# A change to a kernel

A Trainium2 kernel in raw Bass. Each change is traced through the code before it is run; then its result is given, and at the end why.

## The inputs

From the reference program:

~~~python
kernel_name = 'mk_rec_standalone_d1_rec_r8_f56a24'
_drawn_inputs = setup_inputs
def setup_inputs(seed: int=0):
    np.random.seed(seed)
    _w = jnp.asarray
    def _rec_inputs():
        import jax
        import jax.numpy as jnp
        _rk = jax.random.key(seed)
        r_users = jax.random.randint(jax.random.fold_in(_rk, 1), (1024,), 19, 49991, jnp.int32)
        return r_users
    r_users = _rec_inputs()
    def _L0_rec_setup():
        import jax, jax.numpy as jnp
        import numpy as np
        NUM_USERS = 6250
        NUM_ITEMS = 12500
        N_NODES = NUM_USERS + NUM_ITEMS
        NNZ = 250000
        LATENT = 64
        MINI = 16
        N_LAYERS = 3
        BATCH = 1024
        def _propagate(all_emb, rows, cols, vals):
            acc = all_emb
            x = all_emb
            for _ in range(N_LAYERS):
                x = jax.ops.segment_sum(vals[:, None] * x[cols], rows, num_segments=N_NODES)
                acc = acc + x
            return acc / (N_LAYERS + 1)
        def _upsample_nearest(x):
            idx = jnp.arange(LATENT) * MINI // LATENT
            return x[:, idx]
        key = jax.random.key(seed)
        ks = jax.random.split(key, 10)
        return {'emb_user': 0.1 * jax.random.normal(ks[0], (NUM_USERS, LATENT), jnp.float32), 'emb_item': 0.1 * jax.random.normal(ks[1], (NUM_ITEMS, LATENT), jnp.float32), 'bias_user': jnp.zeros((NUM_USERS, 1), jnp.float32), 'bias_item': jnp.zeros((NUM_ITEMS, 1), jnp.float32), 'mm_emb_user': 0.1 * jax.random.normal(ks[2], (NUM_USERS, MINI), jnp.float32), 'mm_emb_item': 0.1 * jax.random.normal(ks[3], (NUM_ITEMS, MINI), jnp.float32), 'graph_vals': jax.random.uniform(ks[4], (NNZ,), jnp.float32) / 32.0, 'users': jax.random.randint(ks[5], (BATCH,), 0, NUM_USERS, jnp.int32), 'graph_rows': jax.random.randint(ks[6], (NNZ,), 0, N_NODES, jnp.int32), 'graph_cols': jax.random.randint(ks[7], (NNZ,), 0, N_NODES, jnp.int32)}
    _L0_rec_all = _L0_rec_setup()
    _L0_rec_in = {k: v for k, v in _L0_rec_all.items() if k in ('emb_user', 'emb_item', 'bias_user', 'bias_item', 'mm_emb_user', 'mm_emb_item', 'graph_vals', 'graph_rows', 'graph_cols')}
    del _L0_rec_all
    return {'r_users': r_users, 'L0_rec_emb_user': _L0_rec_in['emb_user'], 'L0_rec_emb_item': _L0_rec_in['emb_item'], 'L0_rec_bias_user': _L0_rec_in['bias_user'], 'L0_rec_bias_item': _L0_rec_in['bias_item'], 'L0_rec_mm_emb_user': _L0_rec_in['mm_emb_user'], 'L0_rec_mm_emb_item': _L0_rec_in['mm_emb_item'], 'L0_rec_graph_vals': _L0_rec_in['graph_vals'], 'L0_rec_graph_rows': _L0_rec_in['graph_rows'], 'L0_rec_graph_cols': _L0_rec_in['graph_cols']}
def setup_inputs(seed=0):
    import zlib
    import numpy as np
    out = dict(_drawn_inputs(seed))
    spreads = {'L0_rec_bias_user': (0.0, 0.44), 'L0_rec_bias_item': (0.0, 0.1)}
    factors = {'L0_rec_emb_user': 8.0,
     'L0_rec_emb_item': 8.0,
     'L0_rec_mm_emb_user': 8.0,
     'L0_rec_mm_emb_item': 8.0,
     'L0_rec_graph_vals': 8.0}
    for name, (base, spread) in spreads.items():
        noise = np.random.default_rng([zlib.crc32(name.encode()), seed]).standard_normal(out[name].shape)
        drawn = base * np.exp(spread * noise) if base else spread * noise
        out[name] = jnp.asarray(drawn.astype(out[name].dtype))
    for name, factor in factors.items():
        out[name] = (out[name] * factor).astype(out[name].dtype)
    return out
~~~

## The kernel

This version passes the check below. Parts that the changes do not touch are left out, as marked.

~~~python
import itertools
from contextlib import ExitStack
import concourse.bass as bass
from concourse import mybir
FP32 = mybir.dt.float32
BF16 = mybir.dt.bfloat16
I32 = mybir.dt.int32
U16 = mybir.dt.uint16
U8 = mybir.dt.uint8
ALU = mybir.AluOpType
ACT = mybir.ActivationFunctionType
AX = mybir.AxisListType
P = 128
USERS, ITEMS, F, MINI = 6250, 12500, 64, 16
# ... lines 15 to 18 left out
TILES = -(-NODES // P)
# ... lines 20 to 22 left out
T = 1960
LAST_E = NNZ - (P - 1) * T
EVEN_P = (P - 1) // 16 * 16
# ... lines 26 to 32 stand in the diff
PAD = BLOCK - 1
PER_SUPER = PAD * (RUNS - 1) + CHUNK - 1
REAL = -(-(NNZ + SUPERS * PER_SUPER) // CHUNK)
DUMMIES = REAL * CHUNK - NNZ
EXTRA = DUMMIES - SUPERS * PER_SUPER
# ... lines 38 to 40 left out
MWIDE = 16 * ROWS_M
CHUNKS_M = 4 * ROWS_M
SKIP = CHUNKS_M - REAL
CH0 = SKIP // 4 * 4
CHUNKS = CHUNKS_M - CH0
BODIES = CHUNKS // 16
# ... lines 47 to 54 stand in the diff
B_LEN = (HALF - B_FIRST) * WIDE
assert CH0 % 4 == 0 and REST == 4 and 0 < B_EDGE < WIDE
OFFSET = (SKIP - CH0) * P
# ... lines 58 to 65 left out
UNITS = -(-(MOST_BLOCKS + TILES * UB) // UB)
IU = 8
ITERS = -(-UNITS // IU)
ITERS += ITERS % 2
# ... lines 70 to 76 stand in the diff
ROW = PARTS * BLOCK * F // 2 + BLOCK // 2
HROW = ROW // 2
assert POSTS % P == 0 and (POSTS // P) % 4 == 0
# ... lines 80 to 86 left out
PLACE_ONE = {9: 0, 10: 1, 0: 2, 1: 3, 2: 4, 3: 5, 4: 6, 5: 7, 6: 8, 7: 9, 8: 10}
PLACE_TWO = {16: 0, 17: 1, 11: 2, 12: 3, 13: 4, 14: 5, 15: 6, 9: 7, 10: 8, 7: 9, 8: 10}
# ... lines 89 to 106 left out
SIDE = ITEMS // 2
# ... lines 108 to 110 left out
GROUPS = [(q, min(q + 4, SIDE_TURNS)) for q in range(0, SIDE_TURNS, 4)]
# ... lines 112 to 114 left out
SPLIT = 21
SPLITS = TILES // SPLIT
assert SPLITS * SPLIT == TILES
XT = PARTS * F
# ... lines 119 to 121 left out
def build(nc, users, emb_u, emb_i, bias_u, bias_i, mm_u, mm_i, vals, rows, cols, out):
    lanes_d = nc.dram_tensor("lanes_d", [1, CHUNKS_M * CHUNK], BF16)
# ... lines 124 to 134 left out
    posts_flat = posts.rearrange("r w -> (r w)")
    with ExitStack() as ctx:
        def sb(name, shape, dt):
# ... lines 138 to 144 stand in the diff
        new3 = new[:, :].rearrange("p (t f) -> p t f", f=F)
        total3 = total[:, :].rearrange("p (t f) -> p t f", f=F)
        xparts = store[:, :].bitcast(BF16).rearrange("p (t x f) -> p t x f", x=PARTS, f=F)
        xflat = store[:, :].bitcast(BF16)
        keys = [store[:, b * MWIDE:(b + 1) * MWIDE] for b in range(2)]
# ... lines 150 to 153 left out
        cols_i = total[:, T:2 * T].bitcast(I32)
# ... lines 155 to 159 left out
        bits_a = ring[:, 2400:2400 + T].bitcast(I32)
        bits_b = ring[:, 4400:4400 + T].bitcast(I32)
# ... lines 162 to 166 left out
        edge_i = ring[0:1, 9800:9800 + EXTRA].bitcast(I32)
# ... lines 168 to 174 left out
        each, run_f, key_f = (table(1300 + a * 960, PER_SUPER) for a in range(3))
        key_n = table(4200, PER_SUPER).bitcast(I32)
# ... lines 177 to 195 left out
        bits_m = total[:, 0:MWIDE].bitcast(I32)
        lanes_b = total[:, MWIDE:MWIDE + MWIDE // 2].bitcast(BF16)
        vals_m = sb("vals_m", [P, CHUNKS, BLOCK], FP32)
        signs = vals_m[:, 0:7 * P // BLOCK, :].rearrange("p c b -> p (c b)")
        diagonals = vals_m[:, 7 * P // BLOCK:14 * P // BLOCK, :].rearrange("p c b -> p (c b)")
        lanes_m = sb("lanes_m", [P, CHUNKS, BLOCK], BF16)
        dest_m = sb("dest_m", [P, CHUNKS], I32)
        super_d = sb("super_d", [1, CHUNKS], I32)
        unit_off = ring[0:1, 3000:3000 + P * UCOLS].bitcast(I32)
# ... lines 205 to 223 stand in the diff
        lanes_c = [ring[:, 5136 + s * 8:5144 + s * 8].bitcast(BF16).rearrange("p (u e) -> p u e", e=2) for s in range(GOTS)]
        spread = [ring[:, 3088 + s * 1024:4112 + s * 1024].bitcast(BF16).rearrange("p (u l e) -> p u l e", u=IU, e=2) for s in range(2)]
        rated = new[:, 0:MT * 2 * NB].rearrange("p (m a n) -> p m a n", m=MT, a=2)
        sides = ring[:, 0:SIDE_TURNS * 2 * F].rearrange("p (q a f) -> p q a f", a=2, f=F)
        user_sums = ring[:, 6400:6400 + UTILES * F]
        ustage = ring[:, 6400:7424].rearrange("p (m o f) -> p m o f", m=MT, o=2)
# ... lines 230 to 241 stand in the diff
        ones_f = sb("ones_f", [P, P], FP32)
        zeros = sb("zeros", [P, RUNS], FP32)
# ... lines 244 to 258 left out
        psum = ctx.enter_context(nc.psum_tensor("psum", [P, 8, 512], FP32))
        joint = psum[0:SUPERS, 0, 0:TILES]
        above = psum[0:SUPERS, 1, 0:1]
# ... lines 262 to 273 left out
        s_x0 = sem("s_x0")
# ... lines 275 to 282 left out
        s_dkeys = sem("s_dkeys")
# ... lines 284 to 310 left out
        s_lanes = sem("s_lanes")
        s_lanesd = sem("s_lanesd")
        s_decoded = sem("s_decoded")
# ... lines 314 to 317 left out
        s_xr = sem("s_xr")
        s_x2 = sem("s_x2")
        s_x3 = sem("s_x3")
        s_taken = sem("s_taken")
        s_clean = sem("s_clean")
        s_idx = [sem(f"s_idx{b}") for b in range(2)]
# ... lines 324 to 326 left out
        s_hots = sem("s_hots")
        s_sent = sem("s_sent")
# ... lines 329 to 335 stand in the diff
        s_digits = sem("s_digits")
        s_power = sem("s_power")
        s_unit = sem("s_unit")
        s_slots = sem("s_slots")
        s_add = sem("s_add")
# ... lines 341 to 356 left out
        def of_side(a, g):
            first, last = GROUPS[g]
# ... lines 359 to 365 left out
        def pair(of, bit, way):
            at = (PLACE_ONE if way == 1 else PLACE_TWO)[bit]
# ... lines 368 to 396 left out
        MSTEPS_LOW = [8, 7, 6, 5, 4, 3, 2, 1, 0]
# ... lines 398 to 417 left out
        AT_LOW = (AT_M2 + len(MSTEPS_LOW)) % 2
# ... lines 419 to 422 left out
        def _(sp):
# ... lines 424 to 465 left out
            sp.dma_start(marked, places[0:CHUNKS * P, :].rearrange("(p c) o -> p (c o)", p=P)).then_inc(s_marked, 16)
            sp.wait_ge(s_row, 1)
            sp.dma_start(lasts_d.rearrange("o (p e) -> (o p) e", e=1), filled[:, CHUNKS - 1:CHUNKS]).then_inc(s_rowout, 16)
# ... lines 469 to 478 left out
            for q in range(4):
                c = slice(q * CHUNKS // 4, (q + 1) * CHUNKS // 4)
                sp.dma_start(dest_m[:, c], dest_v[:, c], allow_slow_non_contiguous=True).then_inc(s_dest, 16)
            sp.wait_ge(s_lanes, 1)
            by_row = lanes_d.rearrange("o (p e) -> (o p) e", e=WIDE)
            for a, b, s in ((0, HALF, HALF), (HALF, 2 * HALF, 0)):
                sp.dma_start(by_row[a:b, :], lanes_b[s:s + HALF, 0:WIDE]).then_inc(s_lanesd, 16)
            for h in range(2):
                sp.dma_start(by_row[P:ROWS_M, h * 1024:(h + 1) * 1024], lanes_b[h * HALF:(h + 1) * HALF, WIDE:MWIDE]).then_inc(s_lanesd, 16)
            sp.wait_ge(s_lanesd, 64)
# ... lines 489 to 505 stand in the diff
                    sp.wait_ge(s_unit, t + 1)
                    sp.sem_inc(s_sppace, 1)
# ... lines 508 to 515 left out
            sp.dma_start(item_bias[0], bias_rows[0].broadcast_to([P, SIDE])).then_inc(s_bias[0], 16)
# ... lines 517 to 519 left out
            sp.dma_start(item_bias[1], bias_rows[1].broadcast_to([P, SIDE])).then_inc(s_bias[1], 16)
# ... lines 521 to 527 left out
        def _(act):
# ... lines 529 to 570 left out
            def ahead_m(n, at):
                act.wait_ge(s_load, n)
                nc.scalar.activation(loads[1 - at], loads[at], ACT.Copy).then_inc(s_ahead, 1)
# ... lines 574 to 579 left out
            for b in range(6):
                act.wait_ge(s_turned, TN_M2 + 6 + b + 1)
                nc.scalar.activation(loads[AT_M2][:, b * 512:(b + 1) * 512], psum[:, 6 + b % 2, :], ACT.Copy).then_inc(s_lturn, 1)
# ... lines 583 to 586 left out
            for b in range(6):
                act.wait_ge(s_turned, TN_M3 + 6 + b + 1)
                nc.scalar.activation(loads[AT_M3][:, b * 512:(b + 1) * 512], psum[:, 6 + b % 2, :], ACT.Copy).then_inc(s_lturn, 1)
            act.wait_ge(s_decoded, 1)
            act.wait_ge(s_x0, 1)
            act.wait_ge(s_zeroed, 64)
            def cast_one(layer, q):
                a, b = q * SPLIT, (q + 1) * SPLIT
                nc.scalar.activation(xparts[:, a:b, 0, :], new3[:, a:b, :], ACT.Copy).then_inc(s_x1, 1)
            def cast_two(layer, q):
                a, b = q * SPLIT, (q + 1) * SPLIT
                act.wait_ge(s_xr, layer * SPLITS + q + 1)
                nc.scalar.activation(xparts[:, a:b, 1, :], rest[q % 2], ACT.Copy).then_inc(s_x2, 1)
            for layer in range(LAYERS):
                done = layer * CHUNKS
                if layer:
                    act.wait_ge(s_add, layer * ITERS + 2)
                cast_one(layer, 0)
                for q in range(SPLITS):
# ... lines 606 to 631 stand in the diff
                with act.Fori(0, ITERS // GOTS) as i:
                    for g in range(GOTS):
# ... lines 634 to 636 left out
            for g in range(len(GROUPS)):
                act.wait_ge(s_turns, g + 1)
                copy_side(lambda to, of: nc.scalar.activation(to, of, ACT.Copy), 0, g).then_inc(s_side[0], 1)
            act.wait_ge(s_uemb, 16 * MT)
            nc.scalar.activation(ustage, who_emb.rearrange("p m (o f) -> p m o f", o=1).broadcast_to([P, MT, 2, F]),
                                 ACT.Copy, scale=1.0 / (LAYERS + 1) ** 2).then_inc(s_ustage, 1)
# ... lines 643 to 649 left out
        def _(pool):
            pool.iota(iota_i[:, :], pattern=[[1, RUNS]], base=0, channel_multiplier=0).then_inc(s_const, 1)
            pool.iota(lane_i[:, :], pattern=[[1, 1]], base=0, channel_multiplier=1).then_inc(s_const, 1)
            pool.iota(unit_no[:, :], pattern=[[1, UCOLS]], base=0, channel_multiplier=UCOLS).then_inc(s_const, 1)
            pool.iota(nom_i[:, 0:RUNS], pattern=[[PAD, RUNS]], base=0, channel_multiplier=PER_SUPER).then_inc(s_const, 1)
            pool.iota(nom_i[:, RUNS:RUNS + 1], pattern=[[1, 1]], base=PER_SUPER, channel_multiplier=PER_SUPER).then_inc(s_const, 1)
# ... lines 656 to 671 left out
            for n in range(SORT_STEPS):
                if n not in OWN_MASK:
                    greater_of(n)
                if n == MARK_FIRST - 1:
                    pool.iota(order_i, pattern=[[1, CHUNKS]], base=-OFFSET - RAISE, channel_multiplier=CHUNKS).then_inc(s_orders, 1)
# ... lines 677 to 679 left out
                if 0 <= k < MARK_COLS:
                    pool.indirect_dma_start(
                        out=places[:, :], out_offset=bass.IndirectOffsetOnAxis(ap=spot_i[:, k:k + 1], axis=0),
                        in_=spot_v[:, k:k + 1], in_offset=None).then_inc(s_placed, 16)
# ... lines 684 to 694 stand in the diff
                            in_=msg[:, n, :], in_offset=None).then_inc(s_scat[h], 16)
# ... lines 696 to 702 stand in the diff
                pool.indirect_dma_start(
                    out=who_bias[:, m:m + 1], out_offset=None, in_=bias_u[:, :],
                    in_offset=bass.IndirectOffsetOnAxis(ap=who_i[:, 0, m:m + 1], axis=0)).then_inc(s_whobias, 16)
            pool.wait_ge(s_urows, 16)
            for m in range(MT):
                pool.indirect_dma_start(
                    out=who_emb[:, m, :], out_offset=None, in_=user_rows[:, :],
                    in_offset=bass.IndirectOffsetOnAxis(ap=who_i[:, 3, m:m + 1], axis=0)).then_inc(s_uemb, 16)
        @block.vector
        def _(dve):
            chain = [0]
            def link(ins):
                chain[0] += 1
                ins.then_inc(s_dve, 1)
                dve.wait_ge(s_dve, chain[0])
            nc.vector.memset(rows_i[96:P, LAST_E:T], FILL_ROW).then_inc(s_blank, 1)
            nc.vector.memset(cols_i[96:P, LAST_E:T], 0).then_inc(s_blank, 1)
            nc.vector.memset(loads[0][:, T:WIDE], 0.0)
            nc.vector.memset(loads[0][96:P, LAST_E:T], 0.0).then_inc(s_blank, 1)
            nc.vector.memset(new3[:, TILES - 1, :], 0.0)
# ... lines 723 to 730 stand in the diff
            nc.vector.tensor_copy(lane_f[:, 0:1], lane_i[:, :])
            nc.vector.tensor_copy(iota_r[:, :], iota_i[:, :])
# ... lines 733 to 736 left out
            link(nc.vector.tensor_tensor(place_i[:, 0:1], place_i[:, 0:1], place_i[:, 1:2], ALU.bitwise_or))
            link(nc.vector.tensor_scalar(gray_i[:, :], place_i[:, 0:1], 1, None, ALU.logical_shift_right))
# ... lines 739 to 745 stand in the diff
            for b in range(6):
                nc.vector.tensor_scalar(turn_i[:, b:b + 1], gray_i[:, :], b, 1, ALU.logical_shift_right, ALU.bitwise_and)
# ... lines 748 to 752 left out
            for b in range(7):
                of = turn[:, b:b + 1] if b < 6 else back[:, 1:2]
                last = nc.vector.tensor_scalar(diagonals[:, b * P:(b + 1) * P], ident[:, :], of, None, ALU.mult)
            last.then_inc(s_diagonals, 1)
# ... lines 757 to 763 stand in the diff
                if not first:
                    dve.wait_ge(s_hotused, i * 2 + (s - 1))
                of = [b[:, bass.ds(i * (2 * HG) + s * HG, HG)].rearrange("p (g o c) -> p g o c", o=1, c=2) for b in (col_b, row_b)]
                split = SUPERS * HG
                for x, a, n in ((0, 0, SUPERS), (1, split, VALUES)):
                    last = nc.vector.tensor_tensor(hots[s][:, a:a + n * HG].rearrange("p (g v c) -> p g v c", g=PAIRS, c=2),
# ... lines 770 to 776 left out
                for s in range(2):
                    hot_group(i, s, False)
# ... lines 779 to 790 stand in the diff
            nc.vector.memset(keys[0][:, T:WIDE], SENTINEL)
            dve.wait_ge(s_emb, 16 * 5)
# ... lines 793 to 795 left out
            nc.vector.tensor_tensor(new4, new4, small.broadcast_to([P, TILES * MINI, F // MINI]), ALU.add).then_inc(s_x0, 1)
# ... lines 797 to 817 left out
            nc.vector.tensor_scalar(blocks[:, 0:TILES], blocks[:, 0:TILES], 1.0 / BLOCK, None, ALU.mult).then_inc(s_blocks, 1)
            body = PAD * (RUNS - 1)
            nc.vector.tensor_tensor(key_f[:, 0:body].rearrange("p (r e) -> p r e", e=PAD),
                                    taken[:, 1:RUNS].rearrange("p (r o) -> p r o", o=1).broadcast_to([SUPERS, RUNS - 1, PAD]),
                                    each[:, 0:body].rearrange("p (r e) -> p r e", e=PAD), ALU.is_le)
            link(nc.vector.tensor_scalar(key_f[:, body:], each[:, body:], taken[:, RUNS:W], float(256 - (RUNS - 1)), ALU.is_ge, ALU.mult))
# ... lines 824 to 830 stand in the diff
            link(nc.vector.tensor_scalar(units_i, per_tile, float(UB - 1), None, ALU.add))
            link(nc.vector.tensor_scalar(units_i, units_i, UB.bit_length() - 1, None, ALU.logical_shift_right))
# ... lines 833 to 854 left out
            nc.vector.tensor_scalar(unit_word[:, :], unit_tile[:, :], float(TILES - 1), float(F),
                                    ALU.min, ALU.mult).then_inc(s_uword, 1)
# ... lines 857 to 887 left out
            def compare(n, keyed, low, high, low_to, high_to, mask, inplace=False):
# ... lines 889 to 892 left out
                for a, b, m in zip(low, high, mask):
                    last = nc.vector.tensor_tensor(m, a, b, ALU.is_gt)
                last.then_inc(s_mask, 1)
                for a, b, to in zip(low, high, low_to):
                    last = nc.vector.tensor_tensor(to, a, b, ALU.min)
                if inplace:
                    link(last)
                for a, b, to in zip(low, high, high_to):
                    last = nc.vector.tensor_tensor(to, a, b, ALU.max)
# ... lines 902 to 1003 left out
            for b in range(6):
# ... lines 1005 to 1008 left out
                nc.vector.tensor_scalar(to, of, -1.0 / (1 << LIFT) if b < 4 else 1.0, None, ALU.mult).then_inc(s_key, 1)
# ... lines 1010 to 1034 left out
            for b in range(6):
                dve.wait_ge(s_turned, TN_M2 + b + 1)
                nc.vector.tensor_copy(keys[AT_M2][:, b * 512:(b + 1) * 512], psum[:, 6 + b % 2, :]).then_inc(s_key, 1)
            for q, j in enumerate(MSTEPS_LOW):
# ... lines 1039 to 1046 stand in the diff
            dve.wait_ge(s_key, KEY_M3)
            dve.wait_ge(s_lturn, LT_M3)
# ... lines 1049 to 1055 stand in the diff
                of_rows = "p (s o k) -> p s o k"
                nc.vector.tensor_copy(flat_v[:, to].rearrange(of_rows, o=2, k=8), by_row(loads[AT_M3], p))
                nc.vector.tensor_copy(flat_l[:, to].rearrange(of_rows, o=2, k=8), by_row(bits_m, p))
                to = slice((p - P0) * 4, (e - P0) * 4)
                firsts = slice(0, 8, 4)
                last = nc.vector.tensor_copy(super_f[:, to].rearrange(of_rows, o=2, k=2), by_row(other_i, p)[0:1, :, :, firsts])
# ... lines 1062 to 1069 stand in the diff
            dve.sem_inc(s_scaled, 4)
            dve.sem_inc(s_unit, GOTS)
            dve.sem_inc(s_add, 2)
            offs = unit_off[:, :].rearrange("o (i u) -> o i u", u=IU)
            nc.vector.tensor_copy(first_off[:, :].rearrange("o (i u) -> o i u", u=1), offs[:, :, 0:1])
            nc.vector.tensor_tensor(slot_off[:, :].rearrange("o (i u) -> o i u", u=IU), offs,
                                    offs[:, :, 0:1].broadcast_to([1, P * UCOLS // IU, IU]), ALU.subtract).then_inc(s_slots, 1)
            dve.wait_ge(s_slots, 1)
            def keep_rest(layer, q):
                a, b = q * SPLIT, (q + 1) * SPLIT
                dve.wait_ge(s_x1, layer * SPLITS + q + 1)
# ... lines 1081 to 1092 stand in the diff
                dve.wait_ge(s_xr, layer * SPLITS + q + 1)
                nc.vector.tensor_tensor(xparts[:, a:b, 2, :], rest[q % 2], xparts[:, a:b, 1, :], ALU.subtract).then_inc(s_x3, 1)
            for layer in range(LAYERS):
                done = layer * CHUNKS
                dve.wait_ge(s_lanesd, 64)
# ... lines 1098 to 1100 left out
                    if q + 1 < SPLITS:
                        keep_rest(layer, q + 1)
                    third_part(layer, q)
# ... lines 1104 to 1151 stand in the diff
                    for q in range(2):
                        nc.vector.tensor_tensor(spread[s % 2][:, 4 * q:4 * q + 4, :, :],
                                                lanes_c[at_g][:, 4 * q:4 * q + 4, :].rearrange("p u (o e) -> p u o e", o=1).broadcast_to([P, 4, P, 2]),
                                                wide_lane[:, :, :].rearrange("p (o l) e -> p o l e", o=1).broadcast_to([P, 4, P, 2]),
                                                ALU.is_equal).then_inc(s_spread, 1)
                def add(i, s, at_t):
                    it = layer * ITERS + s
                    dve.wait_ge(s_unit, i * 2 + (it + GOTS + 1))
                    dve.wait_ge(s_add, i * 2 + (it + 2))
                    tiles = new[:, bass.ds(at_t, IU * F)]
                    nc.vector.tensor_tensor(tiles, tiles, psum[:, s % 2, :], ALU.add).then_inc(s_add, 1)
                def tiles_at(first, n):
                    return nc.values_load_multi_w_load_instructions(
                        first_off[0:1, bass.ds(first, n)], engines=(mybir.EngineType.DVE,), min_val=0,
                        max_val=(TILES - 1) * F, skip_runtime_bounds_check_because="the chip clamps each to (TILES - 1) * F above")[1]
                prepare(0, 0, 0)
# ... lines 1168 to 1179 stand in the diff
                for a in range(2):
                    tiles = slice(SIDE_TILES[a] + p, SIDE_TILES[a] + e)
                    nc.vector.tensor_tensor(sides[:, p:e, a, :], total3[:, tiles, :], new3[:, tiles, :], ALU.add).then_inc(s_tot, 1)
# ... lines 1183 to 1186 left out
            nc.vector.tensor_copy(users_t, psum[:, 4:6, :].rearrange("p a c -> p (a c)")).then_inc(s_u, 1)
# ... lines 1188 to 1190 left out
            for j, (c, w) in enumerate(RATINGS):
                for m in range(MT):
# ... lines 1193 to 1196 left out
                    for a in range(2):
                        last = nc.vector.tensor_tensor(rated[:, m, a, 0:w], psum[:, n % 4 * 2 + a, 0:w], item_bias[a][:, c:c + w], ALU.add)
                    last.then_inc(s_biased, 1)
        @block.tensor
        def _(pe):
# ... lines 1202 to 1205 left out
            pe.matmul(psum[:, 7, 0:3 * P], ones_f[:, :], diagonals[:, 4 * P:7 * P], start=True, stop=True).then_inc(s_signs, 1)
# ... lines 1207 to 1287 left out
            for layer in range(LAYERS):
                done = layer * CHUNKS
                if layer:
                    pe.wait_ge(s_add, layer * ITERS + 2)
                else:
                    pe.wait_ge(s_lturn, LT_M3)
                    pe.wait_ge(s_decoded, 1)
# ... lines 1295 to 1322 stand in the diff
                        slot_off[0:1, bass.ds(i * (GOTS * IU) + g * IU, IU)], engines=(mybir.EngineType.PE,), min_val=0,
                        max_val=(IU - 1) * F, skip_runtime_bounds_check_because="each tile has a unit, so that IU units in a row meet at most IU tiles")
                    pe.wait_ge(s_add, i * GOTS + (it + 1))
                    pe.matmul(psum[:, s, :], nothing[:, 0:P], nothing[:, :], start=True, stop=True, skip_group_check=True)
                    for u in range(IU):
                        if u % 4 == 0:
                            pe.wait_ge(s_spread, i * (2 * GOTS) + (it * 2 + u // 4 + 1))
# ... lines 1330 to 1333 left out
                    last.then_inc(s_unit, 1)
# ... lines 1335 to 1386 left out
~~~

## The check

Each version is built for the chip and then run in the instruction-level simulator with its race detector on. The run must end, and the outputs must be finite and agree with the reference within bounds. A version can fail by a data race, a semaphore race, a deadlock, NaN or inf, wrong values, a read of memory that it has not written, or a refusal by the build. The simulator fills memory that was never written with NaN and refuses most reads of bytes that still belong to an earlier tile.

## Change 1, to the kernel above

~~~diff
--- before.py
+++ after.py
@@ -26,7 +26,12 @@
 FILL_ROW = 255 * P
 LIFT = 24
 SENTINEL = -float(1 << 100)
-SUPERS = -(-TILES // 2)
+WAYS = 3
+SUPERS = -(-TILES // WAYS)
+assert SUPERS * WAYS == TILES
+THIRD, THIRD_BITS = 171, 9
+assert all(t * THIRD >> THIRD_BITS == t // WAYS for t in range(TILES))
+LANE_ZERO = WAYS * P // 2
 BLOCK = 4
 CHUNK = P * BLOCK
 RUNS = TILES + 2
@@ -47,8 +52,8 @@
 REST = CHUNKS - BODIES * 16
 HALVES = 2 * BODIES + 1
 HALF_LOADS = [HALVES, HALVES - 1]
-SENT_ROWS = [16 * (8 * BODIES + REST), 16 * 8 * BODIES]
-DUOS = CHUNKS // 2
+SENT_ROWS = [16 * (4 * BODIES + REST)] + 3 * [16 * 4 * BODIES]
+QUADS = CHUNKS // 4
 P0 = CH0 // 4
 B_FIRST = (2 * HALF * 1024 - DUMMIES) // WIDE
 B_EDGE = 2 * HALF * 1024 - DUMMIES - B_FIRST * WIDE
@@ -70,7 +75,7 @@
 GOTS = 4
 LOADS = [-(-(ITERS - g) // GOTS) for g in range(GOTS)]
 UNITS = ITERS * IU
-assert (ITERS - 2) % GOTS == 0
+ADD_BODIES = (ITERS - 2) // GOTS
 UCOLS = -(-UNITS // P)
 POSTS = UNITS * UB
 PARTS = 3
@@ -138,7 +143,7 @@
             return ctx.enter_context(nc.sbuf_tensor(name, shape, dt))
         def sem(name):
             return ctx.enter_context(nc.semaphore(name))
-        store = sb("store", [P, (TILES + 1) * XT // 2], FP32)
+        store = sb("store", [P, TILES * XT // 2], FP32)
         new = sb("new", [P, (TILES + IU - 1) * F], FP32)
         total = sb("total", [P, TILES * F], FP32)
         ring = sb("ring", [P, 10400], FP32)
@@ -205,19 +210,19 @@
         slot_off = sb("slot_off", [1, P * UCOLS], I32)
         first_off = sb("first_off", [1, P * UCOLS // IU], I32)
         idx = [ring[:, b * 1024:(b + 1) * 1024].bitcast(BF16) for b in range(2)]
-        hot = [ring[:, 2048 + s * 1024:3072 + s * 1024].bitcast(BF16).rearrange("p (k e) -> p k e", k=2) for s in range(2)]
+        hot = [new[:, s * WAYS * 1024:(s + 1) * WAYS * 1024].bitcast(BF16).rearrange("p (k e) -> p k e", k=WAYS) for s in range(2)]
         msg = ring[:, 4096:4096 + 16 * ROW].rearrange("p (s w) -> p s w", w=ROW)
         halves_m = ring[:, 4096:4096 + 16 * ROW].bitcast(BF16).rearrange("p (q w) -> p q w", w=2 * HROW)
         msg_parts = halves_m[:, :, 0:2 * PARTS * F].rearrange("p q (x w) -> p x q w", x=PARTS)
         msg_lanes = halves_m[:, :, 2 * PARTS * F:2 * HROW]
-        dring = ring[:, 10336:10352].bitcast(I32).rearrange("p (h e) -> p h e", h=2)
-        scaled = [new[:, s * 512:(s + 1) * 512] for s in range(2)]
+        dring = ring[:, 10336:10352].bitcast(I32).rearrange("p (h e) -> p h e", h=4)
+        scaled = [ring[:, 2048 + s * 1024:3072 + s * 1024] for s in range(2)]
         scaled_high = [scaled[s].bitcast(BF16).rearrange("p (q w t) -> p q w t", w=2 * F, t=2)[:, :, :, 1] for s in range(2)]
         scaled_byte = [[scaled[s].bitcast(U8).rearrange("p (e t) -> p e t", t=4)[:, :, t] for t in (1, 0)] for s in range(2)]
-        digits = [new[:, 1024 + s * 512:1536 + s * 512].bitcast(BF16).rearrange("p (k e) -> p k e", k=2) for s in range(2)]
-        power = [new[:, 2048 + s * 256:2304 + s * 256].bitcast(BF16) for s in range(2)]
+        digits = [new[:, 6144 + s * 1024:7168 + s * 1024].bitcast(BF16).rearrange("p (k e) -> p k e", k=2) for s in range(2)]
+        power = [new[:, 8192 + s * 512:8704 + s * 512].bitcast(BF16) for s in range(2)]
         super_f = ring[0:1, 8960:8960 + CHUNKS]
-        rest = [ring[:, s * SPLIT * F:(s + 1) * SPLIT * F].rearrange("p (t f) -> p t f", f=F) for s in range(2)]
+        rest = [ring[:, 5200 + s * SPLIT * F:5200 + (s + 1) * SPLIT * F].rearrange("p (t f) -> p t f", f=F) for s in range(2)]
         got = [of[:, s * IU * HROW:(s + 1) * IU * HROW].rearrange("p (u w) -> p u w", w=HROW) for of in (ring, store) for s in range(2)]
         got_parts = [got[s].rearrange("p u w -> p (u w)").bitcast(BF16).rearrange("p (u w) -> p u w", u=IU) for s in range(GOTS)]
         lanes_t = [got_parts[s][:, :, 2 * PARTS * F:2 * HROW] for s in range(GOTS)]
@@ -230,12 +235,12 @@
         who_emb = ring[:, 9600:10112].rearrange("p (m f) -> p m f", f=F)
         items_t = store[:, 0:SIDE]
         users_t = store[:, SIDE:SIDE + MT * P]
-        item_bias = [store[:, (TILES + 1) * XT // 2 - SIDE:(TILES + 1) * XT // 2], total[:, TILES * F - SIDE:TILES * F]]
+        item_bias = [store[:, TILES * XT // 2 - SIDE:TILES * XT // 2], total[:, TILES * F - SIDE:TILES * F]]
         iota_i = sb("iota_i", [P, RUNS], I32)
         iota_r = sb("iota_r", [P, RUNS], FP32)
         iota_l = sb("iota_l", [P, P], FP32)
         lane_i = sb("lane_i", [P, 1], I32)
-        lane_f = sb("lane_f", [P, 3], FP32)
+        lane_f = sb("lane_f", [P, 1 + WAYS], FP32)
         late = sb("late", [P, 1], FP32)
         ident = sb("ident", [P, P], FP32)
         earlier = sb("earlier", [P, SUPERS], FP32)
@@ -329,7 +334,7 @@
         s_msg = sem("s_msg")
         s_scaled = sem("s_scaled")
         s_high = sem("s_high")
-        s_scat = [sem(f"s_scat{h}") for h in range(2)]
+        s_scat = [sem(f"s_scat{h}") for h in range(4)]
         s_got = [sem(f"s_got{s}") for s in range(GOTS)]
         s_spread = sem("s_spread")
         s_laned = sem("s_laned")
@@ -489,17 +494,18 @@
             sp.wait_ge(s_decoded, 1)
             for layer in range(LAYERS):
                 done = layer * CHUNKS
-                sp.wait_ge(s_x3, (layer + 1) * SPLITS)
-                def lanes(i, h, n):
-                    for b in range(n // 4):
-                        sp.wait_ge(s_hots, i * 8 + (layer * DUOS + h * 4 + b * 2 + 2))
+                if layer:
+                    sp.wait_ge(s_unit, layer * ITERS + GOTS)
+                def lanes(i, quads):
+                    for d in range(quads):
+                        b = d % 2
+                        sp.wait_ge(s_hots, i * 4 + (layer * QUADS + d + 3))
                         sp.sem_inc(s_sppace, 1)
-                        sp.dma_start(idx[b], lanes_d[0:1, bass.ds(i * (16 * CHUNK) + (CH0 + h * 8 + b * 4) * CHUNK, 4 * CHUNK)].broadcast_to([P, 4 * CHUNK])).then_inc(s_idx[b], 16)
+                        sp.dma_start(idx[b], lanes_d[0:1, bass.ds(i * (16 * CHUNK) + (CH0 + d * 4) * CHUNK, 4 * CHUNK)].broadcast_to([P, 4 * CHUNK])).then_inc(s_idx[b], 16)
                 with sp.Fori(0, BODIES) as i:
-                    for h in range(2):
-                        lanes(i, h, 8)
-                lanes(BODIES, 0, REST)
-                for h in range(2):
+                    lanes(i, 4)
+                lanes(BODIES, REST // 4)
+                for h in range(4):
                     sp.wait_ge(s_scat[h], SENT_ROWS[h] * (layer + 1))
                 def load(i, g):
                     t = i * GOTS + (layer * ITERS + g)
@@ -606,26 +612,26 @@
                     if q + 1 < SPLITS:
                         cast_one(layer, q + 1)
                     cast_two(layer, q)
-                def refill(i, h, first, n):
+                def refill(i, h, first):
                     if layer or not first:
-                        act.wait_ge(s_scat[h], i * 128 + layer * SENT_ROWS[h])
-                    at = bass.ds(i * 16 + h * 8, n)
-                    nc.scalar.activation(dring[:, h, 0:n], dest_m[:, at], ACT.Copy)
-                    nc.scalar.activation(msg_lanes[:, h * 16:h * 16 + 2 * n, :], lanes_m[:, at, :].rearrange("p s (a e) -> p (s a) e", e=2), ACT.Copy)
-                def take_apart(i, first, pairs=8):
-                    for d in range(pairs):
+                        act.wait_ge(s_scat[h], i * 64 + layer * SENT_ROWS[h])
+                    at = bass.ds(i * 16 + h * 4, 4)
+                    nc.scalar.activation(dring[:, h, :], dest_m[:, at], ACT.Copy)
+                    nc.scalar.activation(msg_lanes[:, h * 8:h * 8 + 8, :], lanes_m[:, at, :].rearrange("p s (a e) -> p (s a) e", e=2), ACT.Copy)
+                def take_apart(i, first, quads=4):
+                    for d in range(quads):
                         s = d % 2
-                        if d % 4 == 0:
-                            refill(i, d // 4, first, min(8, 2 * pairs - 2 * d))
-                        act.wait_ge(s_scaled, i * 8 + (layer * DUOS + d + 5))
-                        nc.scalar.activation(msg_parts[:, 0, 4 * d:4 * d + 4, :], scaled_high[s], ACT.Copy).then_inc(s_high, 1)
+                        refill(i, d, first)
+                        act.wait_ge(s_scaled, i * 4 + (layer * QUADS + d + 5))
+                        nc.scalar.activation(msg_parts[:, 0, 8 * d:8 * d + 8, :], scaled_high[s], ACT.Copy).then_inc(s_high, 1)
                         for k, scale in enumerate((2.0 ** -15, 2.0 ** -23)):
                             last = nc.scalar.activation(digits[s][:, k, :], scaled_byte[s][k], ACT.Copy, scale=scale)
                         last.then_inc(s_digits, 1)
+                act.wait_ge(s_x2, (layer + 1) * SPLITS)
                 take_apart(0, True)
                 with act.Fori(1, BODIES) as i:
                     take_apart(i, False)
-                take_apart(BODIES, False, REST // 2)
+                take_apart(BODIES, False, REST // 4)
                 def copy_lanes(i, g):
                     act.wait_ge(s_got[g], i * 16 + (layer * LOADS[g] + 1) * 16)
                     nc.scalar.activation(lanes_c[g], lanes_t[g], ACT.Copy).then_inc(s_laned, 1)
@@ -684,11 +690,23 @@
             pool.wait_ge(s_zeroed, 64)
             for layer in range(LAYERS):
                 done = layer * CHUNKS
+                if layer:
+                    pool.wait_ge(s_add, layer * ITERS + 2)
+                else:
+                    pool.wait_ge(s_lanesd, 64)
+                    pool.wait_ge(s_decoded, 1)
+                    pool.wait_ge(s_x0, 1)
+                for q in range(SPLITS):
+                    a, b = q * SPLIT, (q + 1) * SPLIT
+                    if layer == 0:
+                        nc.gpsimd.tensor_copy(total3[:, a:b, :], new3[:, a:b, :]).then_inc(s_taken, 1)
+                    else:
+                        nc.gpsimd.tensor_tensor(total3[:, a:b, :], total3[:, a:b, :], new3[:, a:b, :], ALU.add).then_inc(s_taken, 1)
                 def scatter(i, chunks):
                     for n in range(chunks):
-                        h, c = n // 8, n % 8
-                        if n % 2 == 0:
-                            pool.wait_ge(s_msg, i * 8 + (layer * DUOS + n // 2 + 1))
+                        h, c = n // 4, n % 4
+                        if c == 0:
+                            pool.wait_ge(s_msg, i * 4 + (layer * QUADS + h + 1))
                         pool.sem_inc(s_pace, 1)
                         pool.indirect_dma_start(
                             out=posts[:, :], out_offset=bass.IndirectOffsetOnAxis(ap=dring[:, h, c:c + 1], axis=0),
@@ -696,7 +714,6 @@
                 with pool.Fori(0, BODIES) as i:
                     scatter(i, 16)
                 scatter(BODIES, REST)
-                pool.wait_ge(s_taken, (layer + 1) * SPLITS)
                 pool.memset(new[:, :], 0.0).then_inc(s_clean, 1)
             pool.wait_ge(s_whoidx, 1)
             for m in range(MT):
@@ -723,8 +740,7 @@
             nc.vector.memset(mini[:, TILES - 1, :], 0.0).then_inc(s_blank, 1)
             nc.vector.memset(zeros[:, :], 0.0)
             nc.vector.memset(nothing[:, :], 0.0)
-            nc.vector.memset(xparts[:, TILES, :, :], 0.0)
-            nc.vector.memset(edge_i, (SUPERS << 23) | ((RUNS - 1) << 15))
+            nc.vector.memset(edge_i, (SUPERS << 24) | ((RUNS - 1) << 16))
             link(nc.vector.memset(ones_f[:, :], 1.0))
             dve.wait_ge(s_const, 9)
             dve.sem_inc(s_blank, 1)
@@ -739,7 +755,8 @@
             nc.vector.tensor_scalar(ident[:, :], iota_l[:, :], lane_f[:, 0:1], None, ALU.is_equal)
             nc.vector.tensor_scalar(earlier[:, :], iota_l[:, 0:SUPERS], lane_f[:, 0:1], None, ALU.is_gt).then_inc(s_ready, 1)
             nc.vector.tensor_copy(wide_lane[:, :, :], iota_l[:, :].rearrange("p (l o) -> p l o", o=1).broadcast_to([P, P, 2]))
-            nc.vector.tensor_scalar(lane_f[:, 1:2], lane_f[:, 0:1], float(P), None, ALU.add)
+            for k in range(WAYS):
+                nc.vector.tensor_scalar(lane_f[:, 1 + k:2 + k], lane_f[:, 0:1], float(k * P - LANE_ZERO), None, ALU.add)
             nc.vector.tensor_scalar(late[:, :], lane_f[:, 0:1], float(SUPERS - 1), NEVER, ALU.is_equal, ALU.mult)
             nc.vector.tensor_scalar(edges[:, 0:1], lane_f[:, 0:1], 256.0, 256.0 + RUNS - 1, ALU.mult, ALU.add)
             link(nc.vector.tensor_tensor(gray_i[:, :], gray_i[:, :], place_i[:, 0:1], ALU.bitwise_xor))
@@ -757,7 +774,9 @@
             dve.wait_ge(s_rows, 48)
             dve.wait_ge(s_cols, 48)
             nc.vector.tensor_scalar(bits_a, rows_i, 7, None, ALU.logical_shift_right)
-            link(nc.vector.tensor_scalar(bits_b, cols_i, 8, None, ALU.logical_shift_right))
+            link(nc.vector.tensor_scalar(bits_b, cols_i, 7, None, ALU.logical_shift_right))
+            link(nc.vector.tensor_scalar(bits_b, bits_b, float(THIRD), None, ALU.mult))
+            link(nc.vector.tensor_scalar(bits_b, bits_b, THIRD_BITS, None, ALU.logical_shift_right))
             nc.vector.tensor_copy(row_b, bits_a)
             link(nc.vector.tensor_copy(col_b, bits_b))
             def hot_group(i, s, first):
@@ -779,12 +798,13 @@
             dve.wait_ge(s_hot, HIST)
             key_i = keys[0].bitcast(I32)
             real = key_i[:, 0:T]
-            link(nc.vector.tensor_scalar(bits_b, cols_i, 256.0 * (1 + LIFT), None, ALU.add))
-            nc.vector.tensor_scalar(real, bits_b, 8, 23, ALU.logical_shift_right, ALU.logical_shift_left)
-            nc.vector.tensor_scalar(bits_b, bits_b, 255, 7, ALU.bitwise_and, ALU.logical_shift_left)
+            link(nc.vector.scalar_tensor_tensor(cols_i, bits_b, -float(WAYS * P), cols_i, ALU.mult, ALU.add))
+            link(nc.vector.tensor_scalar(bits_b, bits_b, float(1 + LIFT // 2), None, ALU.add))
+            nc.vector.tensor_scalar(real, bits_b, 24, None, ALU.logical_shift_left)
+            nc.vector.tensor_scalar(cols_i, cols_i, 7, None, ALU.logical_shift_left)
             link(nc.vector.tensor_scalar(bits_a, rows_i, float(P), None, ALU.add))
-            link(nc.vector.tensor_tensor(real, real, bits_b, ALU.bitwise_or))
-            nc.vector.tensor_scalar(bits_b, bits_a, 7, 15, ALU.logical_shift_right, ALU.logical_shift_left)
+            link(nc.vector.tensor_tensor(real, real, cols_i, ALU.bitwise_or))
+            nc.vector.tensor_scalar(bits_b, bits_a, 7, 16, ALU.logical_shift_right, ALU.logical_shift_left)
             link(nc.vector.tensor_scalar(bits_a, bits_a, P - 1, None, ALU.bitwise_and))
             link(nc.vector.tensor_tensor(bits_a, bits_a, bits_b, ALU.bitwise_or))
             link(nc.vector.tensor_tensor(real, real, bits_a, ALU.bitwise_or))
@@ -824,7 +844,7 @@
             nc.vector.tensor_tensor(key_f[:, 0:body], key_f[:, 0:body], run_f[:, 0:body], ALU.add)
             link(nc.vector.tensor_scalar(key_f[:, body:], key_f[:, body:], edges[0:SUPERS, 0:1], None, ALU.add))
             link(nc.vector.tensor_copy(key_n, key_f))
-            nc.vector.tensor_scalar(key_n, key_n, 15, None, ALU.logical_shift_left).then_inc(s_dkeys, 1)
+            nc.vector.tensor_scalar(key_n, key_n, 16, None, ALU.logical_shift_left).then_inc(s_dkeys, 1)
             dve.wait_ge(s_x0, 1)
             nc.vector.memset(b_raw, SENTINEL).then_inc(s_dkeys, 1)
             dve.wait_ge(s_perrow, 1)
@@ -1039,8 +1059,8 @@
                 merge(n, j, 1, KEY_M2 + q, (AT_M2 + q) % 2)
                 n += 1
             dve.wait_ge(s_key, KEY_LOW)
-            link(nc.vector.tensor_scalar(bits_m, keys[AT_LOW].bitcast(I32), 7, 255, ALU.logical_shift_right, ALU.bitwise_and))
-            nc.vector.tensor_copy(lanes_b, bits_m).then_inc(s_lanes, 1)
+            link(nc.vector.tensor_scalar(bits_m, keys[AT_LOW].bitcast(I32), 7, 511, ALU.logical_shift_right, ALU.bitwise_and))
+            nc.vector.tensor_scalar(lanes_b, bits_m, -float(LANE_ZERO), None, ALU.add).then_inc(s_lanes, 1)
             for b in range(6):
                 dve.wait_ge(s_turned, TN_M3 + b + 1)
                 nc.vector.tensor_copy(keys[AT_M3][:, b * 512:(b + 1) * 512], psum[:, 6 + b % 2, :]).then_inc(s_key, 1)
@@ -1049,7 +1069,7 @@
             dve.wait_ge(s_lanes, 1)
             key_i, other_i = keys[AT_M3].bitcast(I32), keys[1 - AT_M3].bitcast(I32)
             link(nc.vector.tensor_scalar(bits_m, key_i, P - 1, None, ALU.bitwise_and))
-            link(nc.vector.tensor_scalar(other_i, key_i, 23, 255, ALU.logical_shift_right, ALU.bitwise_and))
+            link(nc.vector.tensor_scalar(other_i, key_i, 24, 255, ALU.logical_shift_right, ALU.bitwise_and))
             flat_v, flat_l = (of[:, :, :].rearrange("p c b -> p (c b)") for of in (vals_m, lanes_m))
             for p, e, s in PIECE_P:
                 to = slice((p - P0) * 16, (e - P0) * 16)
@@ -1062,8 +1082,7 @@
             link(last)
             link(nc.vector.tensor_scalar(super_f, super_f, 1.0, 0.0, ALU.subtract, ALU.max))
             link(nc.vector.tensor_scalar(super_f, super_f, float(SUPERS - 1), None, ALU.min))
-            nc.vector.tensor_scalar(super_d[:, :], super_f, float(2 * PARTS), None, ALU.mult)
-            nc.vector.memset(xparts[:, TILES, :, :], 0.0).then_inc(s_decoded, 1)
+            nc.vector.tensor_scalar(super_d[:, :], super_f, float(WAYS * PARTS), None, ALU.mult).then_inc(s_decoded, 1)
             dve.wait_ge(s_uoff, 16)
             dve.sem_inc(s_hots, 4)
             dve.sem_inc(s_sent, 2)
@@ -1081,12 +1100,6 @@
                 if q >= 2:
                     dve.wait_ge(s_x3, layer * SPLITS + q - 1)
                 nc.vector.tensor_tensor(rest[q % 2], new3[:, a:b, :], xparts[:, a:b, 0, :], ALU.subtract).then_inc(s_xr, 1)
-            def take(layer, q):
-                a, b = q * SPLIT, (q + 1) * SPLIT
-                if layer == 0:
-                    nc.vector.tensor_copy(total3[:, a:b, :], new3[:, a:b, :]).then_inc(s_taken, 1)
-                else:
-                    nc.vector.tensor_tensor(total3[:, a:b, :], total3[:, a:b, :], new3[:, a:b, :], ALU.add).then_inc(s_taken, 1)
             def third_part(layer, q):
                 a, b = q * SPLIT, (q + 1) * SPLIT
                 dve.wait_ge(s_x2, layer * SPLITS + q + 1)
@@ -1104,48 +1117,43 @@
                 dve.wait_ge(s_x3, (layer + 1) * SPLITS)
                 def scale(i, d, at):
                     by_edge = "p (e f) -> p e f"
-                    nc.vector.tensor_tensor(scaled[d % 2].rearrange(by_edge, f=F), psum[:, d % 4, :].rearrange(by_edge, f=F),
-                                            vals_m[:, bass.ds(i * 16 + 2 * at, 2), :].rearrange("p c b -> p (c b)").rearrange("p (e o) -> p e o", o=1).broadcast_to([P, 8, F]),
+                    nc.vector.tensor_tensor(scaled[d % 2].rearrange(by_edge, f=F), psum[:, 2 * d:2 * d + 2, :].rearrange("p a c -> p (a c)").rearrange(by_edge, f=F),
+                                            vals_m[:, bass.ds(i * 16 + 4 * at, 4), :].rearrange("p c b -> p (c b)").rearrange("p (e o) -> p e o", o=1).broadcast_to([P, 16, F]),
                                             ALU.mult).then_inc(s_scaled, 1)
                 def low_parts(i, d, at):
-                    g = layer * DUOS + at + 1
-                    s, q = d % 2, slice(4 * d, 4 * d + 4)
-                    dve.wait_ge(s_high, i * 8 + g)
-                    nc.vector.tensor_scalar(power[s].bitcast(U16).rearrange("p (q w) -> p q w", q=4), msg_parts[:, 0, q, :].bitcast(U16), 0xFF80, None,
+                    g = layer * QUADS + at + 1
+                    s, q = d % 2, slice(8 * d, 8 * d + 8)
+                    dve.wait_ge(s_high, i * 4 + g)
+                    nc.vector.tensor_scalar(power[s].bitcast(U16).rearrange("p (q w) -> p q w", q=8), msg_parts[:, 0, q, :].bitcast(U16), 0xFF80, None,
                                             ALU.bitwise_and).then_inc(s_power, 1)
-                    dve.wait_ge(s_power, i * 8 + g)
-                    dve.wait_ge(s_digits, i * 8 + g)
-                    nc.vector.tensor_tensor(msg_parts[:, 1:PARTS, q, :], digits[s].rearrange("p k (q w) -> p k q w", q=4),
-                                            power[s].rearrange("p (o q w) -> p o q w", o=1, q=4).broadcast_to([P, 2, 4, 2 * F]),
+                    dve.wait_ge(s_power, i * 4 + g)
+                    dve.wait_ge(s_digits, i * 4 + g)
+                    nc.vector.tensor_tensor(msg_parts[:, 1:PARTS, q, :], digits[s].rearrange("p k (q w) -> p k q w", q=8),
+                                            power[s].rearrange("p (o q w) -> p o q w", o=1, q=8).broadcast_to([P, 2, 8, 2 * F]),
                                             ALU.mult).then_inc(s_msg, 1)
-                def send(i, first, pairs=8):
-                    for d in range(pairs):
-                        h, j = d // 4, d % 4
-                        dve.wait_ge(s_sent, i * 8 + (layer * DUOS + d + 1))
+                def send(i, first, quads=4):
+                    for d in range(quads):
+                        h, b = d // 2, d % 2
+                        dve.wait_ge(s_sent, i * 4 + (layer * QUADS + d + 1))
                         if not (first and d < 2):
-                            if first and d == 2:
-                                dve.wait_ge(s_taken, layer * SPLITS + 2)
-                            scale(i, (d + 6) % 8, d - 2)
-                        if j % 2 == 0:
-                            dve.wait_ge(s_idx[j // 2], i * 32 + (layer * HALF_LOADS[j // 2] + h + 1) * 16)
-                        for k in range(2):
-                            last = nc.vector.tensor_scalar(hot[d % 2][:, k, :], idx[j // 2][:, j % 2 * 2 * CHUNK:(j % 2 + 1) * 2 * CHUNK],
-                                                           lane_f[:, k:k + 1], None, ALU.is_equal)
+                            scale(i, (d + 2) % 4, d - 2)
+                        dve.wait_ge(s_idx[b], i * 32 + (layer * HALF_LOADS[b] + h + 1) * 16)
+                        for k in range(WAYS):
+                            last = nc.vector.tensor_scalar(hot[b][:, k, :], idx[b], lane_f[:, 1 + k:2 + k], None, ALU.is_equal)
                         last.then_inc(s_hots, 1)
                         if not (first and d < 3):
-                            low_parts(i, (d + 5) % 8, d - 3)
-                        if first and d < SPLITS:
-                            take(layer, d)
+                            low_parts(i, (d + 1) % 4, d - 3)
+                dve.wait_ge(s_taken, (layer + 1) * SPLITS)
                 send(0, True)
                 with dve.Fori(1, BODIES) as i:
                     send(i, False)
-                send(BODIES, False, pairs=REST // 2)
-                low_parts(BODIES, 7, -1)
+                send(BODIES, False, quads=REST // 4)
+                low_parts(BODIES, 2, -2)
                 for d in range(2):
-                    dve.wait_ge(s_sent, (layer + 1) * DUOS + d + 1)
-                    scale(BODIES, d, d)
+                    dve.wait_ge(s_sent, (layer + 1) * QUADS + d + 1)
+                    scale(BODIES, (d + 3) % 4, d - 1)
                 for d in range(2):
-                    low_parts(BODIES, d, d)
+                    low_parts(BODIES, (d + 3) % 4, d - 1)
                 def prepare(i, s, at_g):
                     it = layer * ITERS + s
                     dve.wait_ge(s_laned, i * 2 + (it + 1))
@@ -1168,12 +1176,15 @@
                 prepare(0, 1, 1)
                 dve.wait_ge(s_clean, layer + 1)
                 add(0, 0, tiles_at(0, 1)[0])
-                with dve.Fori(0, (ITERS - 2) // GOTS) as i:
+                with dve.Fori(0, ADD_BODIES) as i:
                     at_t = tiles_at(i * GOTS + 1, GOTS)
                     for g in range(GOTS):
                         prepare(i * 2, 2 + g, (2 + g) % GOTS)
                         add(i * 2, 1 + g, at_t[g])
-                add(ITERS // 2, -1, tiles_at(ITERS - 1, 1)[0])
+                for s in range(ADD_BODIES * GOTS + 1, ITERS - 1):
+                    prepare(0, s + 1, (s + 1) % GOTS)
+                    add(0, s, tiles_at(s, 1)[0])
+                add(0, ITERS - 1, tiles_at(ITERS - 1, 1)[0])
             dve.wait_ge(s_add, LAYERS * ITERS + 2)
             nc.vector.tensor_tensor(user_sums, total[:, 0:UTILES * F], new[:, 0:UTILES * F], ALU.add).then_inc(s_tot, 1)
             for p, e in PIECES:
@@ -1295,28 +1306,27 @@
                 def supers(i, n):
                     return nc.values_load_multi_w_load_instructions(
                         super_d[0:1, bass.ds(i * 16 + n, 4)], engines=(mybir.EngineType.PE,), min_val=0,
-                        max_val=(SUPERS - 1) * 2 * PARTS, skip_runtime_bounds_check_because="the chip clamps each above")[1]
+                        max_val=(SUPERS - 1) * WAYS * PARTS, skip_runtime_bounds_check_because="the chip clamps each above")[1]
                 def sums(i, chunks=16):
                     for n in range(chunks):
-                        d, c = n // 2, n % 4
+                        d, c = n // 4, n % 4
                         if c == 0:
                             at_d = supers(i, n)
-                        if n % 2 == 0:
-                            pe.wait_ge(s_hots, i * 8 + (layer * DUOS + d + 5))
-                            pe.wait_ge(s_scaled, i * 8 + (layer * DUOS + d + 1))
+                            pe.wait_ge(s_hots, i * 4 + (layer * QUADS + d + 5))
+                            pe.wait_ge(s_scaled, i * 4 + (layer * QUADS + d + 1))
                         for b in range(BLOCK):
-                            for k in range(2):
-                                of = hot[d % 2][:, k, n % 2 * CHUNK + b * P:n % 2 * CHUNK + (b + 1) * P]
+                            for k in range(WAYS):
+                                of = hot[d % 2][:, k, c * CHUNK + b * P:c * CHUNK + (b + 1) * P]
                                 for x in range(PARTS):
-                                    last = pe.matmul(psum[:, d % 4, (n % 2 * BLOCK + b) * F:(n % 2 * BLOCK + b + 1) * F], of,
+                                    last = pe.matmul(psum[:, 2 * d + c // 2, (c % 2 * BLOCK + b) * F:(c % 2 * BLOCK + b + 1) * F], of,
                                                      xflat[:, bass.ds(at_d[c] * F + (k * XT + x * F), F)],
-                                                     start=(k == 0 and x == 0), stop=(k == 1 and x == PARTS - 1), skip_group_check=True)
-                        if n % 2 == 1:
+                                                     start=(k == 0 and x == 0), stop=(k == WAYS - 1 and x == PARTS - 1), skip_group_check=True)
+                        if c == 3:
                             last.then_inc(s_sent, 1)
                 with pe.Fori(0, BODIES) as i:
                     sums(i)
                 sums(BODIES, chunks=REST)
-                pe.wait_ge(s_scaled, (layer + 1) * DUOS + 4)
+                pe.wait_ge(s_scaled, (layer + 1) * QUADS + 4)
                 def add_up(i, g):
                     s, it = g % 2, layer * ITERS + g
                     _, at_u = nc.values_load_multi_w_load_instructions(
~~~

### Trace

1. The hunks in diff order.
- Constants: `WAYS = 3`, `SUPERS` = 147/3 = 49, `THIRD`, `LANE_ZERO` = 192.
- `SENT_ROWS` has four entries; `DUOS` becomes `QUADS`; `ADD_BODIES` replaces an assert.
- `store` loses the zero tile. `hot` goes to `new`, `digits` and `power` move up within `new`, `scaled` goes to ring 2048:4096, and `rest` goes to ring 5200:7888. `dring` is 4x4, `item_bias[0]` shifts and `lane_f` has four columns.
- `s_scat` has four semaphores.
- SP: idx loads wait on `s_unit` instead of `s_x3`.
- ACT: `refill` per quad, and a new `s_x2` wait.
- Pool: `total` accumulation moves here; scatter goes by quads.
- DVE: edge memset, lane offsets, division by three, key packing with fields at 24/16/7, decode, `scale`/`low_parts`/`send` by quads, and an unrolled tail of adds.
- PE: three ways, two banks per quad.

2. Constants. PER_SUPER = 3·148+511 = 955, so REAL = ceil(296795/512) = 580. The lane DMAs give ROWS_M = 192, CHUNKS_M = 768, SKIP = CH0 = 188, CHUNKS = 580, BODIES = 36 and REST = 4. B_EDGE = 84112−41·2048 = 144, inside its assert. EXTRA = 165 fits at ring 9800. QUADS = 145. `HALF_LOADS` = 73 and 72, matching two loads per body per buffer plus one. Each `s_scat[h]` gains 64 per body, and h = 0 gets 64 more. These agree.

3. Key packing. A real key is (sup+13)<<24 | (tile+1)<<16 | lane<<7 | row lane. Dividing by 2^24 subtracts 24 exponents, which is 12<<24, leaving sup+1. Dummies use `lane*256 + 256 + run` shifted by 16, so also sup+1, and the edge uses 49<<24. The largest real field is 61<<24, positive. Column lane 0..383 fits nine bits. Decode uses >>24, minus 1, clamped to 48. Could int arithmetic lose bits? 146·171 and 48·384 are below 2^24. Lanes −192..191 are exact in bf16, and `lane_f[:, 1+k]` carries the same −192. The links between `bits_b`, `cols_i` and `real` cover each read after write. This closes for the printed lines; other uses of `lane_f[:, 2:3]` would be in left-out lines.

4. Matmul bounds. `super_d` is at most 48·9 = 432. 432·64 + 2·192 + 2·64 + 64 = 28224 = 147·192, the exact width of `xflat`. Every super has three real tiles, so the removed zero tile has no reader here.

5. Sizes. `hot[s]` is 3072 words = 3·2048 bf16. Two take new 0:6144, `digits` 6144:8192 and `power` 8192:9216, below 9856. `scaled` is 1024 words for 16 edges of 64. `users_t` ends at 6250+1024 = 7274 and `item_bias[0]` starts at 14112−6250 = 7862. All disjoint.

6. Quad pipeline, quad g.
- DVE waits `s_sent` ≥ g+1 with a 2 seed, so quad g−2 is finished before its `hot` slot is rewritten.
- PE waits `s_hots` ≥ g+5 (seed 4, hence g+1 built) and `s_scaled` ≥ g+1 (quads up to g−4 evacuated, the same two banks).
- Middle trip i = 1, d = 0: `scale(1, 2, -2)` reads quad 2, banks 4 and 5, vals chunks 8..11. Correct.
- Tail: scales are 2+140+1+2 = 145; low parts are 1+140+1+1+2 = 145. The last scales are quads 143 and 144, slots 1 and 0, and quads 141 and 142 went through `low_parts` first. Good.

7. Layer boundary, since 145 is odd. Quad 144 used `idx[0]` and layer 1 starts on `idx[0]` with `s_hots` ≥ 148, which covers only quads 0..143. Does that overwrite a live idx? SP earlier waited for every `s_scat[h]`, which follows `s_msg` 145 and hence all DVE compares. Closed. `hot[0]` closes by the wait for `s_sent` = 147, and the banks close by `s_scaled` ≥ (layer+1)·QUADS+4.

8. `new` now holds `hot` while x may still be read from it. DVE waits all `s_x3` and then `dve.wait_ge(s_taken, (layer + 1) * SPLITS)` before `send`; the ACT casts were met through `s_x1`. Pool clears `new` after the last `s_msg`, which follows the last PE, ACT and DVE use. Closed.

9. Early idx loads. Ring 0:2048 was `got[0]` (and part of `got[1]`). SP waits `s_unit` ≥ layer·ITERS+GOTS, so all PE unit sums are over, and `rest` no longer lies there. Closed.

10. `rest` now lies inside `msg`, ring 4096:10272. Are its reads over before `msg` is written? `rest[0]` is ring 5200:6544. The last split is q = 6, slot 0. ACT's `cast_two` for q = 6 raises `s_x2` to 7(layer+1). DVE's `third_part(layer, 6)` waits for just that value, then reads `rest[0]` and raises `s_x3`. ACT meanwhile passes `act.wait_ge(s_x2, (layer + 1) * SPLITS)` and enters `take_apart(0, True)`, whose first act is `refill(0, 0, True)`. That comes before the `s_scaled` wait.

11. Addresses of that refill. `msg_lanes[:, 0:8, :]` takes the last word of each 193-word half: 4096+193q+192. For q = 5, 6, 7 this is 5253, 5446 and 5639, all within `rest[0]`. In layer 0 no `s_scat` wait runs; in layers 1 and 2 the wait is for the previous layer's scatters, already met. So no wait on `s_x3` stands between DVE's read and ACT's write. The engines are independent processors synchronized only through semaphores, as the Trainium skill's architecture page says. The DVE read covers 1344 elements per partition, over a microsecond at 0.96 GHz, so the small ACT copies land during it.

12. Does something else hold ACT? The printed lines between the cast loop and the refill contain only the `s_x2` wait. Refill d = 1 comes after `s_scaled` ≥ layer·QUADS+5, hence after DVE's `s_x3` wait, so only the first refill is exposed. DVE's own `low_parts` writes follow that wait as well.

13. Tail of adds. For either residue of (ITERS−2) mod 4, the unrolled loop covers ADD_BODIES·4+1..ITERS−2 and the last add takes ITERS−1. `prepare(0, s + 1, (s + 1) % GOTS)` keeps the slots. No deadlock is visible.

14. Weighing. Counts, keys, banks and sizes close. The open access is ACT's first `msg_lanes` refill against DVE's last `third_part` read of `rest[0]`, met already in layer 0 with both released by the same `s_x2` value. The forecast is a data race in SBUF at ring words 5253, 5446 and 5639.

Verdict before the run: it fails with a data race (chance of passing: 5 in 100).

### Result

The version failed with a data race.

~~~text
RaceCondition: Single-core race (core 0)
READ(ring) without proper synchronization with prior op WRITE(ring) which is Activation instruction #452, but this READ is only synchronized with Activation instructions through #450.
Prior Instruction I-1818 : ACT Activation out=[dt.bfloat16@ring_set+8576:[[20800, 128], [386, 8], [1, 2]]] in=[dt.bfloat16@lanes_m_set:[[2320, 128], [1, 16]], 0, 1, 0] func=ActivationFunctionType.Copy 
Current Instruction I-5490 : DVE TensorTensor wait:S[s_xr]>=7 out=[dt.bfloat16@store_set+24320:[[28224, 128], [192, 21], [1, 64]]] in=[dt.float32@ring_set+5200:[[10400, 128], [1, 1344]], dt.bfloat16@store_set+24256:[[28224, 128], [192, 21], [1, 64]]] op=AluOpType.subtract  update:S[s_x3]++1
~~~

## Trying a fix

Steps 10 and 11 found it: the message's ACT write, `ring_set+8576` with stride 386 in bf16, is the refill of `msg_lanes`; the float32 read at 5200 is the q = 6 `third_part`. ACT must wait for `s_x3`, which that read raises, rather than `s_x2`.

~~~diff
--- before.py
+++ after.py
@@ -628,5 +628,5 @@
                             last = nc.scalar.activation(digits[s][:, k, :], scaled_byte[s][k], ACT.Copy, scale=scale)
                         last.then_inc(s_digits, 1)
-                act.wait_ge(s_x2, (layer + 1) * SPLITS)
+                act.wait_ge(s_x3, (layer + 1) * SPLITS)
                 take_apart(0, True)
                 with act.Fori(1, BODIES) as i:
~~~

`third_part` raises `s_x3` once per split, so the full count orders both `rest` buffers' reads before the first refill. DVE needs only `s_x2` increments that ACT issues earlier, so no cycle arises, and next-layer increments follow ACT's wait. The counts, slots and banks of the quad pipeline close in the printed lines. The remaining risk is SP's earlier idx load in layer 0, or a left-out reader of `new`, `total` or the moved ring ranges. Chance of passing: 82 in 100.

The patched version passed the check.

The run confirms the cure: ACT's first `msg_lanes` refill now follows DVE's last read of `rest[0]`; the patched version was not run on a chip. The full count is what that read requires, so only the overlap of the first refill with `third_part` is given up. The forecast's "DVE needs only `s_x2` increments" is false: `keep_rest` also waits on `s_x1`, which ACT raises earlier too, so no cycle arises. The check asks for no other edit.

## Why change 1 failed

In the kernel before the change, `rest` lay at ring 0:2688, clear of `msg` from 4096, so ACT's refill needed no wait on DVE's reads.

The rule comes from the Trainium skill's architecture page: engines run in parallel and only semaphores order them. A chip can be harmed too, since lane numbers would replace residuals in the third part; that was not run.

The trace in hindsight. The forecast was right, and by the right cause. Steps 10 to 12 decided it: the message does not name `s_x2`, but its bound at ACT #450 and the repair fit the one `s_x2` value that frees both engines. The recount agrees: 296795/512 gives 580 chunks, 36 bodies and 145 quads; 28224 columns; 145 scales and 145 low parts. Step 3 leaves other readers of `lane_f[:, 2:3]` to left-out lines. Step 11's claim that the copies land during the read is a timing estimate, not run. The patched version leaves the key packing, the early idx loads and the tail of adds as they were, which settles those doubts for the simulator.

To carry over. When a scratch buffer moves onto a region that another engine fills, check that the filling engine waits for an increment ordered after the last read, such as the one that this read raises, and not only for one that merely lets that reader start.
